# A change to a kernel

A Trainium2 kernel in raw Bass. Each change is traced through the code before it is run; then its result is given, and at the end why.

## The inputs

The reference program's inputs, by name, type and shape:

~~~text
L0_attn_hidden_states: float32 [8, 256, 256]
L0_attn_Wq: float32 [2048, 256]
L0_attn_Wk: float32 [2048, 256]
L0_attn_Wv: float32 [2048, 256]
L0_attn_Wg: float32 [2048, 256]
L0_attn_Wo: float32 [256, 2048]
L0_attn_Ws1: float32 [16, 256]
L0_attn_Ws2: float32 [1024, 16]
L0_attn_bs2: float32 [1024]
L0_attn_g_norm_weight: float32 [128]
L0_ffn_gate_W_packed: int32 [2048, 128]
L0_ffn_gate_scales: float32 [2048, 8]
L0_ffn_up_W_packed: int32 [2048, 128]
L0_ffn_up_scales: float32 [2048, 8]
L0_ffn_down_W_packed: int32 [256, 1024]
L0_ffn_down_scales: float32 [256, 64]
~~~

## The kernel

This version passes the check below. Parts that the changes do not touch are left out, as marked.

~~~python
from contextlib import ExitStack
import numpy as np
import concourse.bass as bass
from concourse import mybir
F32 = mybir.dt.float32
F32R = mybir.dt.float32r
F16 = mybir.dt.float16
I32 = mybir.dt.int32
ALU = mybir.AluOpType
ACT = mybir.ActivationFunctionType
AX_X = mybir.AxisListType.X
P = 128
B, T, D = 8, 256, 256
H, DK, DV, M = 16, 128, 128, 64
RANK = 16
MLP = 2048
HP = H // 2
BP = B // 2
TOK = 2 * T
KT = D // P
NT = TOK // P
NF = MLP // HP
EPS = 1e-5
CLAMP = 32.0
SCALE = DK ** -0.5
GELU_A, GELU_C = 0.044715, 0.7978845608028654
STEPS = HP * BP
W_VG, W_QK, W_GU, W_OD = range(4)
SC_SLOTS = {"A": (0, 1, 2, 3), "S": (4,), "W": (5, 6, 9, 10), "E": (7, 8)}
SC_STEP = 11
def build(nc, x, w_qkvg, w_packed, w_scaled, w_slot, w_slot1, g_norm, rope_tab, out):
    with ExitStack() as ctx:
        def sb(name, shape, dt=F32):
            return ctx.enter_context(nc.sbuf_tensor(name, shape, dt))
        def sem(name):
            return ctx.enter_context(nc.semaphore(name))
# ... lines 37 to 51 left out
        mask_a = sb("mask_a", [P, 2, P])
        mask_w = sb("mask_w", [P, 2, P])
        ident = sb("ident", [P, P])
        esT = [sb(f"esT{i}", [P, TOK]) for i in range(2)]
        enzT = [sb(f"enzT{i}", [P, TOK]) for i in range(2)]
# ... lines 57 to 62 left out
        G = [sb(f"G{i}", [P, NT * 256]) for i in range(2)]
# ... lines 64 to 86 left out
        bank = [ctx.enter_context(nc.psum_tensor(f"bank{i}", [P, 512], F32)) for i in range(8)]
# ... lines 88 to 94 left out
        ok_full, pT_full, o_full, ogT_full, out_full = (
            sem("ok_full"), sem("pT_full"), sem("o_full"), sem("ogT_full"), sem("out_full"))
        vg_full, qk_full, ffn_full = sem("vg_full"), sem("qk_full"), sem("ffn_full")
        xT_full, h1_full = sem("xT_full"), sem("h1_full")
        A_off, W_off, v_ready, gtanh, p_ready, osq_done = (
            sem("A_off"), sem("W_off"), sem("v_ready"), sem("gtanh"), sem("p_ready"), sem("osq_done"))
        ogT_hi, ff_sq, ff_tanh, inter_hi = sem("ogT_hi"), sem("ff_sq"), sem("ff_tanh"), sem("inter_hi")
        swapped, es_ready, J_ready, w_hi = sem("swapped"), sem("es_ready"), sem("J_ready"), sem("w_hi")
        xh_done, h1_done, ws1_hi = sem("xh_done"), sem("h1_done"), sem("ws1_hi")
        A_diag, W_diag, G_ready, okz_done, mx_done = (
            sem("A_diag"), sem("W_diag"), sem("G_ready"), sem("okz_done"), sem("mx_done"))
# ... lines 106 to 108 left out
        og_done, ogT_lo, acc_done, qe_ready = sem("og_done"), sem("ogT_lo"), sem("acc_done"), sem("qe_ready")
        ff_poly, ff_arg, ff_gelu, inter_done = sem("ff_poly"), sem("ff_arg"), sem("ff_gelu"), sem("inter_done")
        cos_done, sin_done, clip_done, scan_done, enz_ready = (
            sem("cos_done"), sem("sin_done"), sem("clip_done"), sem("scan_done"), sem("enz_ready"))
# ... lines 113 to 127 left out
        def wait(eng, s, value):
            if not isinstance(value, int) or value > 0:
                eng.wait_ge(s, value)
        def tokens(bp, tile=None):
            return slice(bp * TOK, (bp + 1) * TOK) if tile is None else slice(
                bp * TOK + tile * P, bp * TOK + (tile + 1) * P)
        def sc_bank(bp, kind, i=0):
            return sc[(SC_STEP * bp + SC_SLOTS[kind][i]) % 2]
        def each_stage(eng, stage):
            for bp in range(BP):
                stage(0, bp, bp == 0, False)
            with eng.Fori(1, HP - 1) as hp:
                for bp in range(BP):
                    stage(hp, bp, False, False)
            for bp in range(BP):
                stage(HP - 1, bp, False, bp == BP - 1)
        def three(pe, dst, stat, mov, start, stop):
            pe.matmul(dst, stat[0], mov[0], start=start, stop=False)
            pe.matmul(dst, stat[0], mov[1], start=False, stop=False)
            return pe.matmul(dst, stat[1], mov[0], start=False, stop=stop)
        block = ctx.enter_context(nc.Block())
        @block.sync
        def _(sp):
# ... lines 151 to 172 left out
            for bp in range(BP):
                sp.wait_ge(acc_done, 2 * ((HP - 1) * BP + bp + 1))
                sp.dma_start(out_rows[:, bp * NT:(bp + 1) * NT, :],
                             acc[:, bp * NT:(bp + 1) * NT, :]).then_inc(out_sent, 16)
            sp.wait_ge(out_sent, 16 * BP)
        @block.tensor
        def _(pe):
            def project_vg(n, bp, hp, i, free):
                if i == 0:
                    wait(pe, w_lo, 4 * hp + W_VG + 1)
                if free:
                    pe.wait_ge(cos_done, 4 * (n - 1) + i + 1)
                for k in range(KT):
                    mm = three(pe, pj[i][:, :], [a[:, k, tokens(bp, i)] for a in xhl],
                               [w[:, k, :] for w in wvg], k == 0, k == KT - 1)
                mm.then_inc(vg_full, 1)
            def project_qk(n, bp, hp, i, st):
                if i == 0:
                    wait(pe, w_lo, 4 * hp + W_QK + 1)
                if st is None:
                    pe.wait_ge(G_ready, i + 1)
                else:
                    pe.wait_ge(ff_gelu if i % 2 == 0 else inter_done, 2 * st + i // 2 + 1)
                for k in range(KT):
                    mm = three(pe, pj[i][:, :], [w[:, k, i * P:(i + 1) * P] for w in wqk],
                               [a[:, k, tokens(bp)] for a in xhl], k == 0, k == KT - 1)
                mm.then_inc(qk_full, 1)
            def mlp_up(st, bp, hp, i, last):
                if i == 0:
                    wait(pe, w_lo, 4 * hp + W_GU + 1)
                if last:
                    pe.wait_ge(cos_done, 4 * st + i + 1)
                else:
                    pe.wait_ge(G_ready, 4 * (st + 1) + i + 1)
                col = (i % 2 * 2 + i // 2) * P
                for k in range(KT):
                    mm = three(pe, pj[i][:, :], [w[:, k, col:col + P] for w in wgu],
                               [a[:, k, tokens(bp)] for a in xhl], k == 0, k == KT - 1)
                mm.then_inc(ffn_full, 1)
            def slot_scores(n, bp, hp):
                if bp == 0:
                    wait(pe, ws2_in, 16 * BP * (hp + 1))
                g = slice(32 * bp, 32 * bp + RANK + 1)
                pe.matmul(sc_bank((bp - 1) % BP, "S")[:, :] if n is not None else sc[1][:, :],
                          ws2[g, :], h1[g, :], start=True, stop=True).then_inc(S_full, 1)
            def slot_transpose(dst, src):
                for i in range(NT):
                    mm = pe.transpose(dst[:, i * P:(i + 1) * P], src[:, i * P:(i + 1) * P], ident[:, :])
                mm.then_inc(E_full, 1)
            def scores(st, bp, i, hp):
                h, b = i // 2, i % 2
                if b == 0:
                    pe.wait_ge(roped, 4 * st + 2 * h + 2)
                dst = sc_bank(bp, "A", i)
                t0 = b * T
                pe.matmul(dst[:, 0:T], qkT[:, 2 * h + 1, t0:t0 + P], qkT[:, 2 * h, t0:t0 + T],
                          start=True, stop=True)
                pe.matmul(dst[:, T:T + P], qkT[:, 2 * h + 1, t0 + P:t0 + T], qkT[:, 2 * h, t0 + P:t0 + T],
                          start=True, stop=True).then_inc(A_full, 1)
            def slot_reads(st):
                pe.wait_ge(A_off, 4 * st + 4)
                pe.wait_ge(J_ready, 2 * st + 1)
                for b in range(2):
                    for h in range(2):
# ... lines 237 to 243 left out
                        mm = pe.matmul(rg[0][:, c:c + M], a[:, 2, :], esJ[:, 2 * b + 1, h * M:(h + 1) * M],
                                       start=False, stop=True)
                mm.then_inc(ok_full, 1)
            def slot_weights(st, bp, i):
                h, b = i // 2, i % 2
                dst = sc_bank(bp, "W", i)
                g = slice(h * M, (h + 1) * M)
                t0 = b * T
                pe.matmul(dst[:, 0:T], esT[bp % 2][g, t0:t0 + P], qe[g, t0:t0 + T], start=True, stop=True)
                pe.matmul(dst[:, T:T + P], esT[bp % 2][g, t0 + P:t0 + T], qe[g, t0 + P:t0 + T],
                          start=True, stop=True).then_inc(W_full, 1)
            def values(st, bp, b):
                for h in range(2):
                    w = Wt[2 * h + b]
                    v0 = vS[bp % 2][:, 2 * b, h * DV:(h + 1) * DV]
                    v1 = vS[bp % 2][:, 2 * b + 1, h * DV:(h + 1) * DV]
                    c = h * DV
                    pe.matmul(rg[b][:, c:c + DV], w[:, 0, :], v0, start=True, stop=True)
                    c += 256
                    pe.matmul(rg[b][:, c:c + DV], w[:, 1, :], v0, start=True, stop=False)
                    mm = pe.matmul(rg[b][:, c:c + DV], w[:, 2, :], v1, start=False, stop=True)
                mm.then_inc(o_full, 1)
            def gated_transpose(done):
                pe.wait_ge(og_done, 2 * done)
                for h in range(2):
                    for i in range(NT):
                        mm = pe.transpose(rg[h][:, i * P:(i + 1) * P],
                                          og[:, i * 256 + h * DV:i * 256 + (h + 1) * DV], ident[:, :])
                    mm.then_inc(ogT_full, 1)
            def outputs(done, b, hp, free_okz):
                if b == 0:
                    pe.wait_ge(ogT_hi, 2 * done)
                    pe.wait_ge(ogT_lo, 2 * done)
                    pe.wait_ge(inter_lo, 2 * done)
                    wait(pe, w_lo, 4 * hp + W_OD + 1)
                elif free_okz is not None:
                    pe.wait_ge(okz_done, free_okz)
                for tt in range(2):
                    cols = slice((2 * b + tt) * P, (2 * b + tt + 1) * P)
                    for s in range(4):
                        src = ogT if s < 2 else inter
                        mm = three(pe, rg[1 - b][:, tt * D:(tt + 1) * D],
                                   [src[u][s % 2][:, cols] for u in range(2)],
                                   [w[:, s, :] for w in wod], s == 0, s == 3)
                mm.then_inc(out_full, 1)
# ... lines 289 to 297 left out
            def slot_inner(bp, dst):
                pe.wait_ge(xl_done, KT * (bp + 1))
                pe.wait_ge(xh_done, KT * (bp + 1))
                for k in range(KT):
                    mm = three(pe, dst[:, :], [w[:, k, :] for w in ws1_s],
                               [a[:, k, tokens(bp)] for a in xhl], k == 0, k == KT - 1)
                mm.then_inc(h1_full, 1)
# ... lines 305 to 312 left out
            transpose_x(1)
            pe.wait_ge(es_ready, 1)
            slot_transpose(sc[0], esT[0])
            pe.wait_ge(enz_ready, 2)
            slot_transpose(sc[1], enzT[0])
            pe.wait_ge(J_ready, 1)
            slot_inner(1, sc[0])
            for i in range(4):
                project_qk(0, 0, 0, i, None)
            transpose_x(2)
            pe.wait_ge(J_ready, 2)
            slot_inner(2, sc[1])
            transpose_x(3)
            pe.wait_ge(h1_done, 2)
            slot_inner(3, sc[0])
            def stage(hp, bp, first, last):
                st = 4 * hp + bp
                nbp = (bp + 1) % BP
                nhp = hp + 1 if bp == BP - 1 else hp
                php = hp - 1 if bp == 0 else hp
                for i in (0, 1):
                    if first:
                        pe.wait_ge(h1_done, 4 - i)
                    else:
                        pe.wait_ge(W_off, 4 * (st - 1) + i + 3)
                    scores(st, bp, i, hp)
                if not last:
                    project_vg(st + 1, nbp, nhp, 0, True)
                    project_vg(st + 1, nbp, nhp, 1, True)
                pe.wait_ge(A_off, 4 * st + 1)
                scores(st, bp, 2, hp)
                pe.wait_ge(A_off, 4 * st + 2)
                scores(st, bp, 3, hp)
                if not last:
                    project_vg(st + 1, nbp, nhp, 2, True)
                    pe.wait_ge(A_off, 4 * st + 3)
                    slot_scores(st, nbp, nhp)
                if not first:
                    gated_transpose(st)
                if not last:
                    project_vg(st + 1, nbp, nhp, 3, True)
                if first:
                    pe.wait_ge(xl_done, KT * BP)
                    pe.wait_ge(xh_done, KT * BP)
                else:
                    pe.wait_ge(ogT_hi, 2 * st - 1)
                    pe.wait_ge(ogT_lo, 2 * st - 1)
                slot_reads(st)
                if not first:
                    outputs(st, 0, php, None)
                mlp_up(st, bp, hp, 0, last)
                if not first:
                    outputs(st, 1, php, st + 1)
                mlp_up(st, bp, hp, 1, last)
                pe.wait_ge(p_ready, st + 1)
                wait(pe, acc_done, 2 * st - 1)
                for i in range(NT):
                    mm = pe.transpose(rg[1][:, i * P:(i + 1) * P], sm[:, i * P:(i + 1) * P], ident[:, :])
                mm.then_inc(pT_full, 1)
                mlp_up(st, bp, hp, 2, last)
                pe.wait_ge(qe_ready, st + 1)
                pe.wait_ge(A_off, 4 * st + 4)
                slot_weights(st, bp, 0)
                mlp_up(st, bp, hp, 3, last)
                if not last:
                    pe.wait_ge(clip_done, st + 2)
                slot_weights(st, bp, 1)
                if not last:
                    pe.wait_ge(W_off, 4 * st + 1)
                    pe.wait_ge(es_ready, st + 2)
                    slot_transpose(sc_bank(bp, "E", 0), esT[nbp % 2])
                    pe.wait_ge(W_off, 4 * st + 2)
                    pe.wait_ge(enz_ready, 2 * (st + 2))
                    slot_transpose(sc_bank(bp, "E", 1), enzT[nbp % 2])
                    project_qk(st + 1, nbp, nhp, 0, st)
                    pe.wait_ge(J_ready, 2 * (st + 1) + 1)
                else:
                    pe.wait_ge(W_off, 4 * st + 1)
                slot_weights(st, bp, 2)
                if not last:
                    project_qk(st + 1, nbp, nhp, 1, st)
                    pe.wait_ge(J_ready, 2 * (st + 1) + 2)
                else:
                    pe.wait_ge(W_off, 4 * st + 2)
                slot_weights(st, bp, 3)
                if not last:
                    project_qk(st + 1, nbp, nhp, 2, st)
                    project_qk(st + 1, nbp, nhp, 3, st)
                pe.wait_ge(W_off, 4 * st + 3)
                pe.wait_ge(v_ready, 4 * st + 4)
                if first:
                    pe.wait_ge(okz_done, 1)
                else:
                    pe.wait_ge(acc_done, 2 * st)
                values(st, bp, 0)
                pe.wait_ge(W_off, 4 * st + 4)
                values(st, bp, 1)
            each_stage(pe, stage)
            gated_transpose(STEPS)
            outputs(STEPS, 0, HP - 1, None)
            outputs(STEPS, 1, HP - 1, None)
        @block.scalar
        def _(act):
            def split_hi(hp, which):
                if which == W_VG:
                    wait(act, vg_full, 16 * hp)
                    act.wait_ge(raw_in, 16 * hp + 16)
                    dst, src = wvg[0][:, :, :], raw_k[:, :, 512:1024]
                elif which == W_QK:
                    wait(act, qk_full, 16 * hp)
                    act.wait_ge(raw_in, 16 * hp + 16)
                    dst, src = wqk[0][:, :, :], raw_k[:, :, 0:512]
                elif which == W_GU:
                    wait(act, ffn_full, 16 * hp)
                    act.wait_ge(mlp_w, 2 * hp + 2)
                    dst, src = wgu[0][:, :, :], mlp_raw
                else:
                    wait(act, out_full, 8 * hp)
                    act.wait_ge(out_w, 3 * hp + 3)
                    dst, src = wod[0][:, :, :].rearrange("p s c -> p (s c)"), od_raw
                act.activation(dst, src, ACT.Copy).then_inc(w_hi, 1)
            def copy_v(n, par, i):
                act.wait_ge(vg_full, 4 * n + i + 1)
                if i == 0:
                    wait(act, o_full, 2 * (n - 1))
                act.activation(vS[par][:, i, :], pj[i][:, 0:256], ACT.Copy).then_inc(v_ready, 1)
                wait(act, G_ready, 4 * n + i - 1)
                act.activation(th[i % 2][:, :], pj[i][:, 256:512], ACT.Tanh, scale=0.5).then_inc(gtanh, 1)
            def swap_halves(n, i):
                act.wait_ge(qk_full, 4 * n + i + 1)
                wait(act, roped, 4 * n + i - 1)
                act.activation(xs[i % 2][0:64, :], pj[i][64:128, :], ACT.Copy)
                act.activation(xs[i % 2][64:128, :], pj[i][0:64, :], ACT.Copy).then_inc(swapped, 1)
            def slot_exp(n, par):
                act.wait_ge(clip_done, n + 1)
                act.activation(esT[par][:, :], esT[par][:, :], ACT.Exp).then_inc(es_ready, 1)
            def copy_J(n, which, src):
                act.wait_ge(E_full, 2 * n + which + 1)
                if which == 0:
                    wait(act, ok_full, n)
                    act.activation(esJ[:, :, :].rearrange("p n m -> p (n m)"), src, ACT.Copy).then_inc(J_ready, 1)
                else:
                    wait(act, okz_done, n)
                    act.activation(enzJ[:, :], src, ACT.Copy).then_inc(J_ready, 1)
            def off_diagonal(diag, done, dst, bp, kind, st, i, scale):
                act.wait_ge(diag, 4 * st + i + 1)
                act.activation(dst[i][:, 1, :], sc_bank(bp, kind, i)[:, P:2 * P], ACT.Copy,
                               scale=scale).then_inc(done, 1)
            def square_o(st, b):
                act.wait_ge(o_full, 2 * st + b + 1)
                wait(act, ms_done, 2 * st + b)
                act.activation(osq[:, :], rg[b][:, :], ACT.Square).then_inc(osq_done, 1)
            def gated_hi(done, h):
                act.wait_ge(ogT_full, 2 * (done - 1) + h + 1)
                wait(act, out_full, 2 * (done - 1))
                act.activation(ogT[0][h][:, :], rg[h][:, :], ACT.Copy).then_inc(ogT_hi, 1)
            def gate_square(st, e):
                act.wait_ge(ffn_full, 4 * st + 2 * e + 1)
                wait(act, inter_done, 2 * (st - 1) + e + 1)
                act.activation(ffa[e][:, :], pj[2 * e][:, :], ACT.Square).then_inc(ff_sq, 1)
            def gate_tanh(st, e):
                act.wait_ge(ff_arg, 2 * st + e + 1)
                act.activation(ffb[e][:, :], ffb[e][:, :], ACT.Tanh, scale=GELU_C).then_inc(ff_tanh, 1)
            def hidden_hi(st, e):
                act.wait_ge(inter_done, 2 * st + e + 1)
                wait(act, out_full, 2 * st)
                act.activation(inter[0][e][:, :], ffb[e][:, :], ACT.Copy).then_inc(inter_hi, 1)
# ... lines 480 to 507 left out
            inner_copy(3, sc[0])
            split_hi(0, W_GU)
            def stage(hp, bp, first, last):
                st = 4 * hp + bp
                npar = (bp + 1) % 2
                a_args = (A_diag, A_off, At, bp, "A", st)
                w_args = (W_diag, W_off, Wt, bp, "W", st)
                off_diagonal(*a_args, 0, SCALE)
                off_diagonal(*a_args, 1, SCALE)
                if not last:
                    copy_v(st + 1, npar, 0)
                    copy_v(st + 1, npar, 1)
                off_diagonal(*a_args, 2, SCALE)
                off_diagonal(*a_args, 3, SCALE)
                if not last:
                    copy_v(st + 1, npar, 2)
                    slot_exp(st + 1, npar)
                if not first:
                    gated_hi(st, 0)
                    gated_hi(st, 1)
                if not last:
                    copy_v(st + 1, npar, 3)
                act.wait_ge(sub_done, st + 1)
                act.activation(sm[:, :], sm[:, :], ACT.Exp).then_inc(p_ready, 1)
                if first:
                    split_hi(0, W_OD)
                gate_square(st, 0)
                gate_tanh(st, 0)
                if bp == 2 and not (isinstance(hp, int) and hp == HP - 1):
                    split_hi(hp + 1, W_VG)
                gate_square(st, 1)
                off_diagonal(*w_args, 0, 1.0)
                hidden_hi(st, 0)
                gate_tanh(st, 1)
                off_diagonal(*w_args, 1, 1.0)
                if not last:
                    copy_J(st + 1, 0, sc_bank(bp, "E", 0)[:, :])
                    copy_J(st + 1, 1, sc_bank(bp, "E", 1)[:, :])
                hidden_hi(st, 1)
                if not last:
                    swap_halves(st + 1, 0)
                off_diagonal(*w_args, 2, 1.0)
                if not last:
                    swap_halves(st + 1, 1)
                off_diagonal(*w_args, 3, 1.0)
                if not last:
                    swap_halves(st + 1, 2)
                    swap_halves(st + 1, 3)
                square_o(st, 0)
                square_o(st, 1)
                more = not (isinstance(hp, int) and hp == HP - 1)
                if bp == 2 and more:
                    split_hi(hp + 1, W_QK)
                if bp == 3 and more:
                    split_hi(hp + 1, W_GU)
                if bp == 0 and not first:
                    split_hi(hp, W_OD)
            each_stage(act, stage)
            gated_hi(STEPS, 0)
            gated_hi(STEPS, 1)
        @block.vector
        def _(dve):
            cos = rope[:, 0, :].unsqueeze(1).to_broadcast([P, 2, T])
            sin = rope[:, 1, :].unsqueeze(1).to_broadcast([P, 2, T])
            def two(ap):
                return ap.rearrange("p (b t) -> p b t", b=2)
            def diagonal(full, done, dst, bp, kind, st, i, mask, used):
                dve.wait_ge(full, 4 * st + i + 1)
                wait(dve, *used)
                src = sc_bank(bp, kind, i)[:, 0:3 * P].rearrange("p (n t) -> p n t", n=3)
                dve.tensor_tensor(dst[i][:, 0:3:2, :], src[:, 0:3:2, :], mask[:, :, :], ALU.mult).then_inc(done, 1)
            def sum_squares(st, b):
                dve.wait_ge(osq_done, 2 * st + b + 1)
                wait(dve, msn_done, st)
                dve.tensor_reduce(ms[:, 4 * b:4 * b + 4], osq[:, :].rearrange("p (g d) -> p g d", g=4),
                                  AX_X, ALU.add).then_inc(ms_done, 1)
            def norm_arg(done):
                dve.wait_ge(ms_done, 2 * done)
                dve.wait_ge(rs2_done, done)
                wait(dve, mse_done, done - 1)
                dve.tensor_tensor(msn[:, :], ms[:, :], rs2[:, :], ALU.mult).then_inc(msn_done, 1)
                dve.wait_ge(msn_done, done)
                wait(dve, pow_done, done - 1)
                dve.tensor_scalar(mse[:, :], msn[:, :], 1.0 / DV, EPS, ALU.mult, ALU.add).then_inc(mse_done, 1)
            def gate_scale(done):
                dve.wait_ge(pow_done, done)
                wait(dve, og_done, 2 * (done - 1))
                dve.tensor_tensor(scal[:, :], rstd[:, :], rs[:, :], ALU.mult).then_inc(scal_done, 1)
                dve.wait_ge(scal_done, done)
                wait(dve, ogT_full, 2 * (done - 1))
            def gate_o(par, b):
                for q in range(4):
                    c = slice((4 * b + q) * P, (4 * b + q + 1) * P)
                    ins = dve.scalar_tensor_tensor(
                        out=og[:, c], in0=rg[b][:, q * P:(q + 1) * P], scalar=scal[:, 4 * b + q:4 * b + q + 1],
                        in1=G[par][:, c], op0=ALU.mult, op1=ALU.mult)
                ins.then_inc(og_done, 1)
            def gated_lo(done, h):
                dve.wait_ge(ogT_hi, 2 * (done - 1) + h + 1)
                wait(dve, out_full, 2 * (done - 1))
                dve.tensor_tensor(ogT[1][h][:, :], rg[h][:, :], ogT[0][h][:, :].bitcast(F32),
                                  ALU.subtract).then_inc(ogT_lo, 1)
            def clip(n, par, src):
                dve.wait_ge(S_full, n + 1)
                wait(dve, W_full, 4 * (n - 1))
                wait(dve, scan_done, 2 * (n - 1))
                dve.tensor_scalar(esT[par][:, :], src, CLAMP, -CLAMP, ALU.min, ALU.max).then_inc(clip_done, 1)
            def gate_g(n, par, i):
                dve.wait_ge(gtanh, 4 * n + i + 1)
                if i == 0:
                    wait(dve, og_done, 2 * (n - 1))
                dve.scalar_tensor_tensor(out=G[par][:, i * 256:(i + 1) * 256], in0=th[i % 2][:, :], scalar=1.0,
                                         in1=pj[i][:, 256:512], op0=ALU.add, op1=ALU.mult).then_inc(G_ready, 1)
            def cumulate(n, par):
                dve.wait_ge(es_ready, n + 1)
                wait(dve, E_full, 2 * (n - 1))
                wait(dve, qe_ready, n - 1)
                for b in range(2):
                    c = slice(b * T, (b + 1) * T)
                    dve.tensor_tensor_scan(enzT[par][:, c], esT[par][:, c], esT[par][:, c], 0.0,
                                           ALU.add, ALU.max).then_inc(scan_done, 1)
            def invert(n, par, b):
                dve.wait_ge(scan_done, 2 * n + b + 1)
                c = slice(b * T, (b + 1) * T)
                dve.reciprocal(enzT[par][:, c], enzT[par][:, c]).then_inc(enz_ready, 1)
            def softmax_in(st):
                dve.wait_ge(ok_full, st + 1)
                dve.wait_ge(J_ready, 2 * st + 2)
                wait(dve, pT_full, st)
                wait(dve, ssum_done, st)
# ... lines 638 to 641 left out
            def softmax_sum(st):
                dve.wait_ge(p_ready, st + 1)
                wait(dve, rs_done, st)
                dve.tensor_reduce(ssum[:, :], sm[:, :].rearrange("p (g m) -> p g m", m=M),
                                  AX_X, ALU.add).then_inc(ssum_done, 1)
            def softmax_inverse(st):
                dve.wait_ge(ssum_done, st + 1)
                wait(dve, scal_done, st)
                dve.reciprocal(rs[:, :], ssum[:, :]).then_inc(rs_done, 1)
                dve.wait_ge(rs_done, st + 1)
                wait(dve, msn_done, st)
                dve.tensor_tensor(rs2[:, :], rs[:, :], rs[:, :], ALU.mult).then_inc(rs2_done, 1)
            def add_share(done, bp, b):
                dve.wait_ge(out_full, 2 * (done - 1) + b + 1)
                wait(dve, acc_done, 2 * (done - 1) + b)
                a = acc[:, bp * NT + 2 * b:bp * NT + 2 * b + 2, :].rearrange("p n c -> p (n c)")
                dve.tensor_tensor(a, rg[1 - b][:, :], a, ALU.add).then_inc(acc_done, 1)
            def gate_poly(st, e):
                dve.wait_ge(ff_sq, 2 * st + e + 1)
                dve.tensor_scalar(ffa[e][:, :], ffa[e][:, :], GELU_A, 1.0, ALU.mult, ALU.add).then_inc(ff_poly, 1)
            def gate_arg(st, e):
                dve.wait_ge(ff_poly, 2 * st + e + 1)
                wait(dve, inter_lo, 2 * (st - 1) + e + 1)
                dve.tensor_tensor(ffb[e][:, :], pj[2 * e][:, :], ffa[e][:, :], ALU.mult).then_inc(ff_arg, 1)
            def gate_gelu(st, e):
                dve.wait_ge(ff_tanh, 2 * st + e + 1)
                dve.scalar_tensor_tensor(out=ffa[e][:, :], in0=ffb[e][:, :], scalar=1.0, in1=pj[2 * e][:, :],
                                         op0=ALU.add, op1=ALU.mult).then_inc(ff_gelu, 1)
            def hidden(st, e):
                dve.wait_ge(ff_gelu, 2 * st + e + 1)
                dve.tensor_tensor(ffb[e][:, :], pj[2 * e + 1][:, :], ffa[e][:, :], ALU.mult).then_inc(inter_done, 1)
            def slot_query(st, par):
                dve.wait_ge(pT_full, st + 1)
                wait(dve, W_full, 4 * st)
                dve.tensor_tensor(qe[:, :], rg[1][:, :], enzT[par][:, :], ALU.mult).then_inc(qe_ready, 1)
            def rope_cos(n, i):
                dve.wait_ge(swapped, 4 * n + i + 1)
                wait(dve, roped, 4 * n + i - 1)
                dve.tensor_tensor(two(ra[i % 2][:, :]), two(pj[i][:, :]), cos, ALU.mult).then_inc(cos_done, 1)
            def rope_sin(n, i):
                dve.tensor_tensor(two(xs[i % 2][:, :]), two(xs[i % 2][:, :]), sin, ALU.mult).then_inc(sin_done, 1)
            def decode(hp):
                dve.wait_ge(packed_in, 16 * hp + 16)
                base = 5 * hp
                dve.tensor_scalar(packed[:, :], packed[:, :], 0xFF, None, ALU.bitwise_and).then_inc(code_step, 1)
                dve.wait_ge(code_step, base + 1)
                dve.scalar_tensor_tensor(out=codes[:, :], in0=packed[:, :], scalar=12, in1=packed[:, :],
# ... lines 689 to 696 left out
            def dequantise(hp):
                halves = packed[:, :].bitcast(F16).rearrange("p (n two) -> p n two", two=2)
                dve.wait_ge(code_step, 5 * hp + 5)
                dve.wait_ge(scaled_in, 16 * hp + 16)
                dve.wait_ge(w_lo, 4 * hp + W_QK + 1)
                for k in range(KT):
                    dve.scalar_tensor_tensor(out=mlp_raw[:, k, :], in0=halves[:, 0:512, k], scalar=2.0 ** 14,
# ... lines 704 to 710 left out
            def normalise(bp):
# ... lines 712 to 721 left out
                dve.wait_ge(mv_done, (bp + 1) * NT)
                dve.tensor_scalar(mse[:, 0:NT], mv[:, :, 1], EPS, None, ALU.add).then_inc(var_done, 1)
                dve.wait_ge(xpow_done, bp + 1)
                if bp:
# ... lines 726 to 755 left out
            def stage(hp, bp, first, last):
# ... lines 757 to 760 left out
                w_args = (W_full, W_diag, Wt, bp, "W", st)
                diagonal(*a_args, 0, mask_a, (ok_full, st))
                if not first:
                    sum_squares(st - 1, 1)
                diagonal(*a_args, 1, mask_a, (ok_full, st))
                if not first:
                    norm_arg(st)
                    gate_scale(st)
                    gate_o(npar, 0)
                diagonal(*a_args, 2, mask_a, (ok_full, st))
                if not first:
                    gate_o(npar, 1)
                diagonal(*a_args, 3, mask_a, (ok_full, st))
                if not last:
                    gate_g(st + 1, npar, 0)
                    gate_g(st + 1, npar, 1)
                    clip(st + 1, npar, sc_bank(bp, "S")[:, :])
                    gate_g(st + 1, npar, 2)
                if not first:
                    gated_lo(st, 0)
                    gated_lo(st, 1)
                if not last:
                    cumulate(st + 1, npar)
                    gate_g(st + 1, npar, 3)
                softmax_in(st)
                if not last:
                    invert(st + 1, npar, 0)
                if not first:
                    add_share(st, pbp, 0)
                if not last:
                    invert(st + 1, npar, 1)
                softmax_sum(st)
                if not first:
                    add_share(st, pbp, 1)
                softmax_inverse(st)
                gate_poly(st, 0)
                gate_arg(st, 0)
                slot_query(st, par)
                gate_gelu(st, 0)
                gate_poly(st, 1)
                diagonal(*w_args, 0, mask_w, (o_full, 2 * st))
                gate_arg(st, 1)
                hidden(st, 0)
                diagonal(*w_args, 1, mask_w, (o_full, 2 * st))
                gate_gelu(st, 1)
                hidden(st, 1)
                if not last:
                    rope_cos(st + 1, 0)
                    rope_sin(st + 1, 0)
                diagonal(*w_args, 2, mask_w, (o_full, 2 * st))
                if not last:
                    rope_cos(st + 1, 1)
                    rope_sin(st + 1, 1)
                diagonal(*w_args, 3, mask_w, (o_full, 2 * st))
                if not last:
                    rope_cos(st + 1, 2)
                    rope_sin(st + 1, 2)
                    rope_cos(st + 1, 3)
                    rope_sin(st + 1, 3)
                sum_squares(st, 0)
                if bp == 1 and more:
                    decode(hp + 1)
                if bp == 3 and more:
                    dequantise(hp + 1)
            each_stage(dve, stage)
            sum_squares(STEPS - 1, 1)
            norm_arg(STEPS)
            gate_scale(STEPS)
            gate_o((BP - 1) % 2, 0)
            gate_o((BP - 1) % 2, 1)
            gated_lo(STEPS, 0)
# ... lines 832 to 835 left out
        def _(pool):
            def split_lo(hp, which):
                pool.wait_ge(w_hi, 4 * hp + which + 1)
                if which == W_VG:
                    dst, src, hi = wvg[1][:, :, :], raw_k[:, :, 512:1024], wvg[0][:, :, :]
                elif which == W_QK:
                    dst, src, hi = wqk[1][:, :, :], raw_k[:, :, 0:512], wqk[0][:, :, :]
                elif which == W_GU:
                    dst, src, hi = wgu[1][:, :, :], mlp_raw, wgu[0][:, :, :]
                else:
                    dst, src, hi = (wod[1][:, :, :].rearrange("p s c -> p (s c)"), od_raw,
                                    wod[0][:, :, :].rearrange("p s c -> p (s c)"))
                pool.tensor_tensor(dst, src, hi.bitcast(F32), ALU.subtract).then_inc(w_lo, 1)
            def rotate(n, i):
                pool.wait_ge(cos_done, 4 * n + i + 1)
                pool.wait_ge(sin_done, 4 * n + i + 1)
                wait(pool, A_full, 4 * n)
                pool.tensor_tensor(qkT[:, i, :], ra[i % 2][:, :], xs[i % 2][:, :], ALU.add).then_inc(roped, 1)
            def norm_pow(done):
                pool.wait_ge(mse_done, done)
                wait(pool, scal_done, done - 1)
                pool.tensor_tensor(rstd[:, :], mse[:, :], mhalf[:, :], ALU.pow).then_inc(pow_done, 1)
            def subtract_max(st):
                pool.wait_ge(mx_done, st + 1)
                s = sm[:, :].rearrange("p (g m) -> p g m", m=M)
                pool.tensor_tensor(s, s, mx[:, :].unsqueeze(2).to_broadcast([P, 8, M]),
                                   ALU.subtract).then_inc(sub_done, 1)
            def hidden_lo(st, e):
                pool.wait_ge(inter_hi, 2 * st + e + 1)
                pool.tensor_tensor(inter[1][e][:, :], ffb[e][:, :], inter[0][e][:, :].bitcast(F32),
                                   ALU.subtract).then_inc(inter_lo, 1)
            pool.memset(mhalf[:, :], -0.5)
            pool.memset(ident[:, :], 0.0)
            pool.memset(mask_a[:, :, :], SCALE).then_inc(const_set, 1)
            pool.memset(mask_w[:, :, :], 1.0).then_inc(const_set, 1)
            pool.memset(h1[:, :], 1.0).then_inc(const_set, 2)
            pool.wait_ge(const_set, 4)
# ... lines 873 to 892 left out
            x_pow(3)
            split_lo(0, W_GU)
            def stage(hp, bp, first, last):
                st = 4 * hp + bp
                more = not (isinstance(hp, int) and hp == HP - 1)
                if not first:
                    norm_pow(st)
                subtract_max(st)
                if first:
                    split_lo(0, W_OD)
                if bp == 2 and more:
                    split_lo(hp + 1, W_VG)
                hidden_lo(st, 0)
                hidden_lo(st, 1)
                if not last:
                    for i in range(4):
                        rotate(st + 1, i)
                if bp == 2 and more:
                    split_lo(hp + 1, W_QK)
                if bp == 3 and more:
                    split_lo(hp + 1, W_GU)
                if bp == 0 and not first:
                    split_lo(hp, W_OD)
            each_stage(pool, stage)
            norm_pow(STEPS)
def lay_out(a):
    c = np.ascontiguousarray
    def heads(w):
        return w.reshape(HP, 2, P, P, KT).transpose(0, 3, 4, 1, 2)
    q, k, v, g = (heads(a[f"L0_attn_{n}"]) for n in ("Wq", "Wk", "Wv", "Wg"))
    qk = np.stack([q, k], axis=4).reshape(HP, P, KT, 512)
    vg = np.stack([v, g], axis=3).reshape(HP, P, KT, 512)
    qkvg = np.concatenate([qk, vg], axis=3).reshape(HP, P, KT * 1024)
    def units(w):
        return w.reshape(HP, P, 2, w.shape[1]).transpose(0, 3, 2, 1).reshape(HP, w.shape[1], 2 * P)
# ... lines 928 to 946 left out
def kernel(**inputs):
# ... lines 948 to 952 left out
    args = [nc.dram_tensor(f"in_{n}", a.shape, mybir.dt.from_np(a.dtype), kind="ExternalInput").ap()
            for n, a in arrays.items()]
    out = nc.dram_tensor("out_0", (B, T, D), F32, kind="ExternalOutput").ap()
# ... lines 956 to 959 left out
~~~

## The check

Each version is built for the chip and then run in the instruction-level simulator with its race detector on. The run must end, and the outputs must be finite and agree with the reference within bounds. A version can fail by a data race, a semaphore race, a deadlock, NaN or inf, wrong values, a read of memory that it has not written, or a refusal by the build. The simulator fills memory that was never written with NaN and refuses most reads of bytes that still belong to an earlier tile.

## Change 1, to the kernel above

~~~diff
--- before.py
+++ after.py
@@ -26,7 +26,7 @@
 GELU_A, GELU_C = 0.044715, 0.7978845608028654
 STEPS = HP * BP
 W_VG, W_QK, W_GU, W_OD = range(4)
-SC_SLOTS = {"A": (0, 1, 2, 3), "S": (4,), "W": (5, 6, 9, 10), "E": (7, 8)}
+SC_SLOTS = {"A": (0, 1, 2, 3), "S": (4,), "W": (5, 6, 7, 8), "E": (9, 10)}
 SC_STEP = 11
 def build(nc, x, w_qkvg, w_packed, w_scaled, w_slot, w_slot1, g_norm, rope_tab, out):
     with ExitStack() as ctx:
@@ -181,29 +181,23 @@
                 if i == 0:
                     wait(pe, w_lo, 4 * hp + W_VG + 1)
                 if free:
-                    pe.wait_ge(cos_done, 4 * (n - 1) + i + 1)
+                    pe.wait_ge(ff_gelu if i % 2 == 0 else inter_done, 2 * (n - 1) + i // 2 + 1)
                 for k in range(KT):
                     mm = three(pe, pj[i][:, :], [a[:, k, tokens(bp, i)] for a in xhl],
                                [w[:, k, :] for w in wvg], k == 0, k == KT - 1)
                 mm.then_inc(vg_full, 1)
-            def project_qk(n, bp, hp, i, st):
+            def project_qk(n, bp, hp, i):
                 if i == 0:
                     wait(pe, w_lo, 4 * hp + W_QK + 1)
-                if st is None:
-                    pe.wait_ge(G_ready, i + 1)
-                else:
-                    pe.wait_ge(ff_gelu if i % 2 == 0 else inter_done, 2 * st + i // 2 + 1)
+                pe.wait_ge(G_ready, 4 * n + i + 1)
                 for k in range(KT):
                     mm = three(pe, pj[i][:, :], [w[:, k, i * P:(i + 1) * P] for w in wqk],
                                [a[:, k, tokens(bp)] for a in xhl], k == 0, k == KT - 1)
                 mm.then_inc(qk_full, 1)
-            def mlp_up(st, bp, hp, i, last):
+            def mlp_up(st, bp, hp, i):
                 if i == 0:
                     wait(pe, w_lo, 4 * hp + W_GU + 1)
-                if last:
-                    pe.wait_ge(cos_done, 4 * st + i + 1)
-                else:
-                    pe.wait_ge(G_ready, 4 * (st + 1) + i + 1)
+                pe.wait_ge(cos_done, 4 * st + i + 1)
                 col = (i % 2 * 2 + i // 2) * P
                 for k in range(KT):
                     mm = three(pe, pj[i][:, :], [w[:, k, col:col + P] for w in wgu],
@@ -318,7 +312,7 @@
             pe.wait_ge(J_ready, 1)
             slot_inner(1, sc[0])
             for i in range(4):
-                project_qk(0, 0, 0, i, None)
+                project_qk(0, 0, 0, i)
             transpose_x(2)
             pe.wait_ge(J_ready, 2)
             slot_inner(2, sc[1])
@@ -334,23 +328,23 @@
                     if first:
                         pe.wait_ge(h1_done, 4 - i)
                     else:
-                        pe.wait_ge(W_off, 4 * (st - 1) + i + 3)
+                        pe.wait_ge(J_ready, 2 * st + i + 1)
                     scores(st, bp, i, hp)
+                mlp_up(st, bp, hp, 0)
+                mlp_up(st, bp, hp, 1)
+                for i in (2, 3):
+                    pe.wait_ge(A_off, 4 * st + i - 1)
+                    scores(st, bp, i, hp)
+                mlp_up(st, bp, hp, 2)
+                if not last:
+                    pe.wait_ge(A_off, 4 * st + 3)
+                    slot_scores(st, nbp, nhp)
+                mlp_up(st, bp, hp, 3)
+                if not first:
+                    gated_transpose(st)
                 if not last:
                     project_vg(st + 1, nbp, nhp, 0, True)
                     project_vg(st + 1, nbp, nhp, 1, True)
-                pe.wait_ge(A_off, 4 * st + 1)
-                scores(st, bp, 2, hp)
-                pe.wait_ge(A_off, 4 * st + 2)
-                scores(st, bp, 3, hp)
-                if not last:
-                    project_vg(st + 1, nbp, nhp, 2, True)
-                    pe.wait_ge(A_off, 4 * st + 3)
-                    slot_scores(st, nbp, nhp)
-                if not first:
-                    gated_transpose(st)
-                if not last:
-                    project_vg(st + 1, nbp, nhp, 3, True)
                 if first:
                     pe.wait_ge(xl_done, KT * BP)
                     pe.wait_ge(xh_done, KT * BP)
@@ -360,44 +354,28 @@
                 slot_reads(st)
                 if not first:
                     outputs(st, 0, php, None)
-                mlp_up(st, bp, hp, 0, last)
+                if not last:
+                    project_vg(st + 1, nbp, nhp, 2, True)
                 if not first:
                     outputs(st, 1, php, st + 1)
-                mlp_up(st, bp, hp, 1, last)
+                if not last:
+                    project_vg(st + 1, nbp, nhp, 3, True)
                 pe.wait_ge(p_ready, st + 1)
                 wait(pe, acc_done, 2 * st - 1)
                 for i in range(NT):
                     mm = pe.transpose(rg[1][:, i * P:(i + 1) * P], sm[:, i * P:(i + 1) * P], ident[:, :])
                 mm.then_inc(pT_full, 1)
-                mlp_up(st, bp, hp, 2, last)
-                pe.wait_ge(qe_ready, st + 1)
-                pe.wait_ge(A_off, 4 * st + 4)
-                slot_weights(st, bp, 0)
-                mlp_up(st, bp, hp, 3, last)
-                if not last:
-                    pe.wait_ge(clip_done, st + 2)
-                slot_weights(st, bp, 1)
-                if not last:
-                    pe.wait_ge(W_off, 4 * st + 1)
-                    pe.wait_ge(es_ready, st + 2)
-                    slot_transpose(sc_bank(bp, "E", 0), esT[nbp % 2])
-                    pe.wait_ge(W_off, 4 * st + 2)
-                    pe.wait_ge(enz_ready, 2 * (st + 2))
-                    slot_transpose(sc_bank(bp, "E", 1), enzT[nbp % 2])
-                    project_qk(st + 1, nbp, nhp, 0, st)
-                    pe.wait_ge(J_ready, 2 * (st + 1) + 1)
-                else:
-                    pe.wait_ge(W_off, 4 * st + 1)
-                slot_weights(st, bp, 2)
-                if not last:
-                    project_qk(st + 1, nbp, nhp, 1, st)
-                    pe.wait_ge(J_ready, 2 * (st + 1) + 2)
-                else:
-                    pe.wait_ge(W_off, 4 * st + 2)
-                slot_weights(st, bp, 3)
-                if not last:
-                    project_qk(st + 1, nbp, nhp, 2, st)
-                    project_qk(st + 1, nbp, nhp, 3, st)
+                for i in range(4):
+                    if not last:
+                        project_qk(st + 1, nbp, nhp, i)
+                    if i == 0:
+                        pe.wait_ge(qe_ready, st + 1)
+                        pe.wait_ge(A_off, 4 * st + 4)
+                    elif i > 1:
+                        pe.wait_ge(W_off, 4 * st + i - 1)
+                    elif not last:
+                        pe.wait_ge(clip_done, st + 2)
+                    slot_weights(st, bp, i)
                 pe.wait_ge(W_off, 4 * st + 3)
                 pe.wait_ge(v_ready, 4 * st + 4)
                 if first:
@@ -405,6 +383,12 @@
                 else:
                     pe.wait_ge(acc_done, 2 * st)
                 values(st, bp, 0)
+                if not last:
+                    pe.wait_ge(es_ready, st + 2)
+                    slot_transpose(sc_bank(bp, "E", 0), esT[nbp % 2])
+                    pe.wait_ge(W_off, 4 * st + 4)
+                    pe.wait_ge(enz_ready, 2 * (st + 2))
+                    slot_transpose(sc_bank(bp, "E", 1), enzT[nbp % 2])
                 pe.wait_ge(W_off, 4 * st + 4)
                 values(st, bp, 1)
             each_stage(pe, stage)
@@ -512,56 +496,47 @@
                 npar = (bp + 1) % 2
                 a_args = (A_diag, A_off, At, bp, "A", st)
                 w_args = (W_diag, W_off, Wt, bp, "W", st)
+                more = not (isinstance(hp, int) and hp == HP - 1)
                 off_diagonal(*a_args, 0, SCALE)
                 off_diagonal(*a_args, 1, SCALE)
+                if bp == 1:
+                    split_hi(hp, W_OD)
+                gate_square(st, 0)
+                gate_tanh(st, 0)
+                if bp == 3 and more:
+                    split_hi(hp + 1, W_VG)
+                off_diagonal(*a_args, 2, SCALE)
+                off_diagonal(*a_args, 3, SCALE)
+                gate_square(st, 1)
+                if not last:
+                    slot_exp(st + 1, npar)
+                gate_tanh(st, 1)
+                if not first:
+                    gated_hi(st, 0)
+                    gated_hi(st, 1)
                 if not last:
                     copy_v(st + 1, npar, 0)
                     copy_v(st + 1, npar, 1)
-                off_diagonal(*a_args, 2, SCALE)
-                off_diagonal(*a_args, 3, SCALE)
-                if not last:
-                    copy_v(st + 1, npar, 2)
-                    slot_exp(st + 1, npar)
-                if not first:
-                    gated_hi(st, 0)
-                    gated_hi(st, 1)
-                if not last:
-                    copy_v(st + 1, npar, 3)
+                if bp == 3 and more:
+                    split_hi(hp + 1, W_QK)
                 act.wait_ge(sub_done, st + 1)
                 act.activation(sm[:, :], sm[:, :], ACT.Exp).then_inc(p_ready, 1)
-                if first:
-                    split_hi(0, W_OD)
-                gate_square(st, 0)
-                gate_tanh(st, 0)
-                if bp == 2 and not (isinstance(hp, int) and hp == HP - 1):
-                    split_hi(hp + 1, W_VG)
-                gate_square(st, 1)
-                off_diagonal(*w_args, 0, 1.0)
+                if not last:
+                    copy_v(st + 1, npar, 2)
+                    copy_v(st + 1, npar, 3)
                 hidden_hi(st, 0)
-                gate_tanh(st, 1)
-                off_diagonal(*w_args, 1, 1.0)
+                hidden_hi(st, 1)
+                if bp == 3 and more:
+                    split_hi(hp + 1, W_GU)
+                for i in range(4):
+                    if not last:
+                        swap_halves(st + 1, i)
+                    off_diagonal(*w_args, i, 1.0)
+                square_o(st, 0)
                 if not last:
                     copy_J(st + 1, 0, sc_bank(bp, "E", 0)[:, :])
                     copy_J(st + 1, 1, sc_bank(bp, "E", 1)[:, :])
-                hidden_hi(st, 1)
-                if not last:
-                    swap_halves(st + 1, 0)
-                off_diagonal(*w_args, 2, 1.0)
-                if not last:
-                    swap_halves(st + 1, 1)
-                off_diagonal(*w_args, 3, 1.0)
-                if not last:
-                    swap_halves(st + 1, 2)
-                    swap_halves(st + 1, 3)
-                square_o(st, 0)
                 square_o(st, 1)
-                more = not (isinstance(hp, int) and hp == HP - 1)
-                if bp == 2 and more:
-                    split_hi(hp + 1, W_QK)
-                if bp == 3 and more:
-                    split_hi(hp + 1, W_GU)
-                if bp == 0 and not first:
-                    split_hi(hp, W_OD)
             each_stage(act, stage)
             gated_hi(STEPS, 0)
             gated_hi(STEPS, 1)
@@ -669,6 +644,7 @@
                                          op0=ALU.add, op1=ALU.mult).then_inc(ff_gelu, 1)
             def hidden(st, e):
                 dve.wait_ge(ff_gelu, 2 * st + e + 1)
+                dve.wait_ge(ffn_full, 4 * st + 2 * e + 2)
                 dve.tensor_tensor(ffb[e][:, :], pj[2 * e + 1][:, :], ffa[e][:, :], ALU.mult).then_inc(inter_done, 1)
             def slot_query(st, par):
                 dve.wait_ge(pT_full, st + 1)
@@ -765,23 +741,30 @@
                 diagonal(*a_args, 1, mask_a, (ok_full, st))
                 if not first:
                     norm_arg(st)
+                gate_poly(st, 0)
+                gate_arg(st, 0)
+                if not first:
                     gate_scale(st)
                     gate_o(npar, 0)
                 diagonal(*a_args, 2, mask_a, (ok_full, st))
+                gate_gelu(st, 0)
+                diagonal(*a_args, 3, mask_a, (ok_full, st))
+                hidden(st, 0)
                 if not first:
                     gate_o(npar, 1)
-                diagonal(*a_args, 3, mask_a, (ok_full, st))
-                if not last:
-                    gate_g(st + 1, npar, 0)
-                    gate_g(st + 1, npar, 1)
+                gate_poly(st, 1)
+                if not last:
                     clip(st + 1, npar, sc_bank(bp, "S")[:, :])
-                    gate_g(st + 1, npar, 2)
+                gate_arg(st, 1)
+                gate_gelu(st, 1)
+                hidden(st, 1)
                 if not first:
                     gated_lo(st, 0)
                     gated_lo(st, 1)
                 if not last:
+                    gate_g(st + 1, npar, 0)
                     cumulate(st + 1, npar)
-                    gate_g(st + 1, npar, 3)
+                    gate_g(st + 1, npar, 1)
                 softmax_in(st)
                 if not last:
                     invert(st + 1, npar, 0)
@@ -789,39 +772,24 @@
                     add_share(st, pbp, 0)
                 if not last:
                     invert(st + 1, npar, 1)
+                    gate_g(st + 1, npar, 2)
                 softmax_sum(st)
+                softmax_inverse(st)
                 if not first:
                     add_share(st, pbp, 1)
-                softmax_inverse(st)
-                gate_poly(st, 0)
-                gate_arg(st, 0)
-                slot_query(st, par)
-                gate_gelu(st, 0)
-                gate_poly(st, 1)
-                diagonal(*w_args, 0, mask_w, (o_full, 2 * st))
-                gate_arg(st, 1)
-                hidden(st, 0)
-                diagonal(*w_args, 1, mask_w, (o_full, 2 * st))
-                gate_gelu(st, 1)
-                hidden(st, 1)
-                if not last:
-                    rope_cos(st + 1, 0)
-                    rope_sin(st + 1, 0)
-                diagonal(*w_args, 2, mask_w, (o_full, 2 * st))
-                if not last:
-                    rope_cos(st + 1, 1)
-                    rope_sin(st + 1, 1)
-                diagonal(*w_args, 3, mask_w, (o_full, 2 * st))
-                if not last:
-                    rope_cos(st + 1, 2)
-                    rope_sin(st + 1, 2)
-                    rope_cos(st + 1, 3)
-                    rope_sin(st + 1, 3)
-                sum_squares(st, 0)
-                if bp == 1 and more:
+                if bp == 2 and more:
                     decode(hp + 1)
                 if bp == 3 and more:
                     dequantise(hp + 1)
+                if not last:
+                    gate_g(st + 1, npar, 3)
+                slot_query(st, par)
+                for i in range(4):
+                    if not last:
+                        rope_cos(st + 1, i)
+                        rope_sin(st + 1, i)
+                    diagonal(*w_args, i, mask_w, (o_full, 2 * st))
+                sum_squares(st, 0)
             each_stage(dve, stage)
             sum_squares(STEPS - 1, 1)
             norm_arg(STEPS)
@@ -897,22 +865,19 @@
                 more = not (isinstance(hp, int) and hp == HP - 1)
                 if not first:
                     norm_pow(st)
+                if bp == 1:
+                    split_lo(hp, W_OD)
+                if bp == 3 and more:
+                    split_lo(hp + 1, W_VG)
+                    split_lo(hp + 1, W_QK)
                 subtract_max(st)
-                if first:
-                    split_lo(0, W_OD)
-                if bp == 2 and more:
-                    split_lo(hp + 1, W_VG)
                 hidden_lo(st, 0)
                 hidden_lo(st, 1)
+                if bp == 3 and more:
+                    split_lo(hp + 1, W_GU)
                 if not last:
                     for i in range(4):
                         rotate(st + 1, i)
-                if bp == 2 and more:
-                    split_lo(hp + 1, W_QK)
-                if bp == 3 and more:
-                    split_lo(hp + 1, W_GU)
-                if bp == 0 and not first:
-                    split_lo(hp, W_OD)
             each_stage(pool, stage)
             norm_pow(STEPS)
 def lay_out(a):
~~~

### Trace

1. The hunks in order.
- `SC_SLOTS`: W takes slots 5 to 8 and E takes 9 and 10; touches `sc[0]`, `sc[1]`.
- `project_vg` waits on `ff_gelu`/`inter_done`, `project_qk` on `G_ready`, `mlp_up` on `cos_done`; touches `pj[0..3]`.
- The prologue call of `project_qk` drops an argument.
- TensorE stage: `mlp_up` first, then `project_vg`, then `project_qk` between `slot_weights`; the E transposes follow `values(st, bp, 0)`; scores 0 and 1 wait on `J_ready`.
- ScalarE stage: gate work early, `W_OD` split at bp 1, the other splits at bp 3, `copy_J` late.
- `hidden` gains a wait on `ffn_full`.
- VectorE stage: reordered, `decode` at bp 2, `dequantise` in mid-stage.
- GpSimd stage: the `split_lo` calls move.
No new buffer, shape or operand appears; `more` is only defined earlier.

2. Score banks. The bank is (11·bp + slot) % 2, so each slot reuses the bank of slot − 2; four stages make 44 slots, an even number, so the wrap keeps parity. Is each earlier reader awaited?
- A0 (slot 11) follows E0 (9): `J_ready >= 2*st+1`, raised by `copy_J(st, 0)`. For st=1 the prologue gave 2 and stage 0 gives 3 and 4; the waits are 3 and 4.
- A2, A3: `A_off >= 4st+1`, `4st+2`. S: `4st+3`. W0: `4st+4`. `off_diagonal` waits on the diagonal semaphore first, so VectorE's read is included.
- W1 follows S: `clip_done >= st+2`. At st=31 no S exists, and `A_off >= 128` covers A2.
- W2, W3: `W_off >= 4st+1`, `4st+2`.
- E0 follows W2: `W_off >= 4st+3` stands before `values(st, bp, 0)`. E1 follows W3: `W_off >= 4st+4`.
All eleven slots have their guard.

3. The `pj` banks now cycle qk(st), mlp(st), vg(st+1), qk(st+1).
- `mlp_up` waits `cos_done >= 4st+i+1`; `rope_cos` came after `swapped`, so both readers are done. For st=0 this needs 1 to 4 from the prologue, whose lines are left out; the old `project_vg(1)` waited for those same values.
- `project_vg(st+1, i)`: i=0 needs `ff_gelu >= 2st+1`, i=1 `inter_done >= 2st+1`, i=2 `ff_gelu >= 2st+2`, i=3 `inter_done >= 2st+2`. `gate_gelu` is the last reader of `pj[2e]` and `hidden` the only reader of `pj[2e+1]`.
- `project_qk(n, i)` waits `G_ready >= 4n+i+1`, which follows `gtanh`.
Can `hidden` read `pj[2e+1]` before it is filled? The new `ffn_full >= 4st+2e+2` is 2 and 4 at st=0, and 126 and 128 at st=31, the second and fourth `mlp_up`. That closes it.

4. Weight splits. Do the counts `4*hp + which + 1` still match issue order? Prologue: VG 1, QK 2, GU 3. Stage 1: OD 4. Stage 3: VG 5, QK 6, GU 7. Stage 5: OD 8. ScalarE and GpSimd follow this same sequence.
Overwrites at stage 3: `vg_full >= 16` and `qk_full >= 16` are reached by the prologue plus stages 0 to 2, and `ffn_full >= 16` by the four `mlp_up` of stage 3. At stage 5 `out_full >= 8` covers `outputs(1..4)`, the last readers of `wod` for hp 0. Readers: `outputs(1)` needs `w_lo >= 4`, `project_vg(4)` 5, `project_qk(4)` 6, `mlp_up(4)` 7, `outputs(5)` 8, `outputs(29)` 32. Each is raised before that point without needing it.

5. First half of a middle stage, st=5: is there a cycle? TensorE: scores 0,1, mlp 0,1, [A_off 21] scores 2, [22] scores 3, mlp 2, [23] S, mlp 3, [og_done 10] `gated_transpose`. ScalarE: off 0,1, OD split, square 0 (`ffn_full` 21), tanh 0, off 2,3, square 1 (`ffn_full` 23), `slot_exp` (`clip_done` 7), tanh 1. VectorE: diag 0, `sum_squares(4, 1)`, diag 1, `norm_arg`, poly 0, arg 0, `gate_scale` (GpSimd's `norm_pow` is first in its stage), `gate_o` 0, diag 2, gelu 0, diag 3, hidden 0, `gate_o` 1, poly 1, `clip`, arg 1, gelu 1, hidden 1 (`ffn_full` 24). `og_done` 10 depends only on mlp 1 and scores 3, both issued before the transpose. Every wait resolves.

6. Second half at st=3, with the splits. GpSimd: `split_lo` VG, QK, then `subtract_max`. ScalarE's QK split stands after `copy_v(4, 0)` and `copy_v(4, 1)`, which need `project_vg(4)` and so only `w_lo >= 5`. It precedes `wait_ge(sub_done)`, so the chain runs forward. VectorE `gate_g(4, 2)` needs `gtanh` 19, from `copy_v(4, 2)` after the Exp; the Exp needs `softmax_in`, earlier on VectorE. `dequantise(1)` needs `w_lo >= 6` and follows `add_share(3, 1)`, which needs `outputs(3, 1)` and `okz_done` 4. ScalarE's GU split waits `mlp_w >= 4`; `copy_v(4, 3)` before it needs only `G_ready` 18. `swap_halves(4, 2)` needs `roped` 17; `rotate(4, 0)` follows `hidden_lo` and `split_lo` GU, whose ScalarE producers precede the swaps. No cycle appears.

7. MLP buffers, now live for longer. `gate_arg(st, e)` overwrites `ffb[e]` after `inter_lo >= 2(st-1)+e+1`, which follows `inter_hi`. `hidden_hi(st, e)` overwrites `inter[0][e]` after `out_full >= 2st`, and `outputs(st, 0)` needs only `inter_lo >= 2st` from the stage before. `gate_square` overwrites `ffa[e]` after `inter_done >= 2(st-1)+e+1`. Each write has its own semaphore, so nothing leans on the VectorE drain, which the Trainium skill's page "VectorE: DVE Perf Modes" says is no fence.

8. `rg` banks. `gated_transpose` needs `og_done >= 2st`; `slot_reads` needs `ogT_hi`, `ogT_lo >= 2st-1`; the p transpose needs `acc_done >= 2st-1`; `values(…, 0)` needs `acc_done >= 2st`; `values(…, 1)` writes `rg[1]` after the `qe_ready >= st+1` wait kept at i=0. The removed TensorE block carried waits on `qe_ready`, `A_off`, `clip_done`, `W_off`, `es_ready`, `enz_ready` and `J_ready`; each reappears in the new code.

9. Later E transposes. `clip(st+1)` writes `esT[npar]` after `W_full >= 4st`; that parity was transposed in stage st−2, before those matmuls, and the Trainium skill's page "TensorE: Matmul & The Clock Gate" states that matmuls end in program order. `cumulate(st+1)` waits `E_full >= 2st`, the count after the transposes for n=st−1. `copy_J` keeps `ok_full` and `okz_done`; `slot_reads(st)` waits `J_ready >= 2st+1`, `softmax_in` `2st+2`. `square_o(st, 1)` needs `values(…, 1)` and `ms_done >= 2st+1` from `sum_squares(st, 0)`, neither dependent on it.

10. `softmax_inverse` ahead of `add_share(…, 1)` keeps `scal_done` and `msn_done`, both raised earlier in the stage. `gate_g(st+1, npar, 0)` waits `og_done >= 2st`. The SyncE load lines and the bodies of `decode` and `dequantise` are partly left out. The printed wait `w_lo >= 4hp+2` in `dequantise` implies the earlier GU and OD splits have finished their reads.

11. Weighing. The printed lines show no race, miscount or cycle in the first, middle or last stages. The riskiest new access is `hidden` reading `pj[2e+1]` soon after `mlp_up`, closed by `dve.wait_ge(ffn_full, 4 * st + 2 * e + 2)`; next is scores 0 and 1 over the E banks, closed by `pe.wait_ge(J_ready, 2 * st + i + 1)`. The remaining doubt lies in the unprinted load order. The version is expected to pass.

Verdict before the run: it passes the check (chance of passing: 85 in 100).

### Result

The version passed the check.

## Why change 1 passed

A near version failed with a data race:

~~~text
PsumBankConflict: PSUM bank conflict (core 0): DVE READ(bank3) and the earlier PE WRITE(bank3) both use PSUM bank 3, partitions 0-31, and nothing orders them: the earlier instruction is PE instruction #146 and engine DVE is only synchronized with PE instructions through #140.
Prior Instruction I-313 :  PE Matmult out=[dt.float32@bank3_set:[[512, 128], [1, 512]]] in=[dt.float32r@xh_set+2048:[[4096, 128], [1, 512]], dt.float32r@wgu_lo_set+896:[[1024, 128], [1, 128]]] start_tensor_calc=False stop_tensor_calc=True tile_size=(128, 128) tile_position=(0, 0)  update:S[ffn_full]++1
[cut]
~~~

From that version to this one:

~~~diff
--- before.py
+++ after.py
@@ -645,4 +645,5 @@
             def hidden(st, e):
                 dve.wait_ge(ff_gelu, 2 * st + e + 1)
+                dve.wait_ge(ffn_full, 4 * st + 2 * e + 2)
                 dve.tensor_tensor(ffb[e][:, :], pj[2 * e + 1][:, :], ffa[e][:, :], ALU.mult).then_inc(inter_done, 1)
             def slot_query(st, par):
~~~

The weakest place is `hidden`, where VectorE reads `pj[2 * e + 1]`, the bank that `mlp_up(st, bp, hp, 2e+1)` fills. Its old wait, `ff_gelu >= 2 * st + e + 1`, leads back through `gate_tanh` and `gate_square` only to `ffn_full >= 4 * st + 2 * e + 1`, the matmuls into `pj[2 * e]`.

In the original kernel the order of the stage covered the gap: `slot_query` waited on `pT_full`, raised after `mlp_up` 1, and the W `diagonal` calls waited on `W_full`, the second raised after `mlp_up` 3. The change moves `hidden` ahead of those waits. `hidden(st, 0)` still follows `diagonal(*a_args, 3, ...)`, whose scores come after `mlp_up` 1. `hidden(st, 1)` follows only `clip`, and `slot_scores` is issued before `mlp_up(st, bp, hp, 3)`.

The near version's message fits: PE's write to `bank3` from `wgu_lo_set`, carrying `ffn_full++`, is unordered with a DVE read. The offset 896 in `wgu_lo_set` is 512 + 384, and 384 is `col` for i=3, so the write is the last matmul of `mlp_up` 3 into `pj[3]`. The six instructions from #141 to #146 match that group of `KT` times three matmuls, and the reader is `hidden(st, 1)`. The added `dve.wait_ge(ffn_full, 4 * st + 2 * e + 2)` asks for 4 at st=0, e=1, the fourth `mlp_up`.

The rule comes from the message and from the Trainium skill's page "PSUM — Partial Sum Buffer": two engines on one bank and quadrant need a semaphore between them. The chip was not run.

The trace in hindsight. Step 3 decided it: it asked whether `hidden` could read `pj[2e+1]` early and closed that with the new `ffn_full` wait; 2, 4, 126 and 128 recount correctly. Step 5 says `og_done` 10 "depends only on mlp 1 and scores 3"; that holds for this stage's TensorE work, since `ffn_full` 21 and 22 are mlp 0 and mlp 1. It also needs `pow_done` 5 from `norm_pow` and, in `gate_scale`, `ogT_full` 8 from the stage before. All come before the transpose, so the conclusion stands. Step 6 says `copy_v(4, 3)` needs only `G_ready` 18; it also waits for `vg_full` 20 from `project_vg(4, 3)`, which does not depend on the GU split, so no cycle follows. Step 3's prologue counts of `cos_done` and step 10's load order rested on left-out lines; the pass settles both for the simulator only.

To carry over. When a stage is reordered, trace each PSUM reader's waits back to the matmul group that fills its own bank, because a wait on a neighbouring bank's count may have been enough only through unrelated waits that stood earlier in the old order.
